# A change to a kernel

A Trainium2 kernel in raw Bass. Each change is traced through the code before it is run; then its result is given, and at the end why.

## The inputs

The reference program's inputs, by name, type and shape:

~~~text
x: float32 [6250, 256]
src: int32 [200000]
dst: int32 [200000]
L0_gnn_w1: float32 [256, 256]
L0_gnn_b1: float32 [256]
L0_gnn_g1: float32 [256]
L0_gnn_bt1: float32 [256]
L0_gnn_wg: float32 [512, 512]
L0_gnn_bg: float32 [512]
L0_gnn_gg: float32 [512]
L0_gnn_btg: float32 [512]
L0_gnn_w2: float32 [256, 512]
L0_gnn_b2: float32 [256]
L0_gnn_g2: float32 [256]
L0_gnn_bt2: float32 [256]
L0_ffn_Wr: float32 [256, 8]
L0_ffn_br: float32 [8]
L0_ffn_W1: float32 [8, 256, 256]
L0_ffn_b1: float32 [8, 256]
L0_ffn_g1: float32 [8, 256]
L0_ffn_be1: float32 [8, 256]
L0_ffn_m1: float32 [8, 256]
L0_ffn_v1: float32 [8, 256]
L0_ffn_W2: float32 [8, 256, 256]
L0_ffn_b2: float32 [8, 256]
L0_ffn_g2: float32 [8, 256]
L0_ffn_be2: float32 [8, 256]
L0_ffn_m2: float32 [8, 256]
L0_ffn_v2: float32 [8, 256]
L0_ffn_Wo: float32 [8, 256, 256]
L0_ffn_bo: float32 [8, 256]
~~~

## The kernel

This version passes the check below. Parts that the changes do not touch are left out, as marked.

~~~python
from contextlib import ExitStack
import numpy as np
import concourse.bass as bass
from concourse import mybir
F32 = mybir.dt.float32
F32R = mybir.dt.float32r
BF16 = mybir.dt.bfloat16
I32 = mybir.dt.int32
ALU = mybir.AluOpType
ACT = mybir.ActivationFunctionType
AXX = mybir.AxisListType.X
P = 128
N = 6250
C = 256
KC = C // P
E = 200000
NE = 8
NT = -(-N // P)
TPC = 7
NCH = NT // TPC
CW = TPC * P
NP = NT * P
TAIL = N - (NT - 1) * P
CUT = 512
PIECES = ((0, CUT), (CUT, CW - CUT))
LASTP = ((0, CUT), (CUT, CW - CUT - (NP - N)))
HW = CW // 2
NG = 7
# ... lines 29 to 34 stand in the diff
PSLOT = STEPS - NPE
PG = ROUNDS - 2
# ... lines 37 to 42 stand in the diff
HCOL = NG * NG
EPS = 1e-5
BN_EPS = 0.001
# ... lines 46 to 49 left out
EW = 3 * KC * C
PW = EW // 2
STEPN = NE * (NT // TPC)
assert NCH * TPC == NT and WIN * P >= E and (P - 1) * WIN < E and HR * HCOL >= WIN and HR == 4 * NE == PG and PG * NPE == P and SLOTS * NG == NT
class Plan:
# ... lines 55 to 58 left out
    def region(self, *names_sizes):
        at, out = self.base, {}
        for name, size in names_sizes:
            out[name] = at
            at += -(-size // 64) * 64
            assert at <= self.top, (name, at, self.top)
        return out, at
    def at(self, name, shape, dtype, offset):
        return self.nc.alloc_sbuf_tensor_at(name, shape, dtype, offset=offset)
def build(nc, io):
    ctx = ExitStack()
    with ctx:
        plan = Plan(nc)
        spare = []
        def sem(name):
            return spare.pop() if spare else ctx.enter_context(nc.semaphore(name))
        def wait(eng, s, value):
            eng.wait_ge(s, value)
        res_d = nc.dram_tensor("res_d", (NP, C), F32, kind="Internal").ap()
        runs = nc.dram_tensor("runs", (N + P * WIN, C), F32, kind="Internal").ap()
        wsp = nc.dram_tensor("wsp", (NE, P, 2 * EW), F32, kind="Internal").ap()
        srcT_d = nc.dram_tensor("srcT_d", (PG, NPE * P), F32, kind="Internal").ap()
        MAT = KC * NP * 4
        small = [("ident", P * 4), ("vecs", 2048), ("stats", 4 * 2 * NCH * 6 * 4), ("fine", 2048),
                 ("pos", NT * 4)]
# ... lines 84 to 151 left out
        def layer_stats(dve, arr, c, s_done):
# ... lines 153 to 158 left out
            dve.sem_inc(s_done, 1)
# ... lines 160 to 163 left out
        places = sub(free0, ("zT", MAT), ("gT", 2 * MAT), ("ring", 0), ("src", WIN * 4), ("pen", WIN * 4), ("oh", SLOTS * NPE * P * 4),
# ... lines 165 to 168 left out
        ring = plan.at("ring", [P, STEPS, C], F32, places["zT"])
        src_i = plan.at("src_i", [P, WIN], I32, places["src"])
        pen = plan.at("pen", [P, WIN], F32, places["pen"])
# ... lines 172 to 199 left out
        ones = plan.at("ones", [P, P], F32, p2["ones"])
# ... lines 201 to 206 left out
        nodeneg = plan.at("nodeneg", [P, NT], F32, p2["nodeneg"])
# ... lines 208 to 218 left out
        s_x = [sem(f"s_x{c}") for c in range(NCH)]
        s_vec, s_w1, s_rg, s_rb, s_dst = sem("s_vec"), sem("s_w1"), sem("s_rg"), sem("s_rb"), sem("s_dst")
        s_zero, s_idn, s_w1s, s_wh, s_wl, s_bb, s_sgn = (sem("s_" + k) for k in "zero idn w1s wh wl bb sgn".split())
        s_mv, s_sd, s_rs, s_h0, s_T, s_hi, s_lo = (sem("s_" + k) for k in "mv sd rs h0 T hi lo".split())
        s_Z, s_z, s_xr, s_store = sem("s_Z"), sem("s_z"), sem("s_xr"), sem("s_store")
        s_bnd, s_src = sem("s_bnd"), sem("s_src")
        s_bnv, s_bsd = sem("s_bnv"), sem("s_bsd")
# ... lines 226 to 233 left out
        def bn_moments(dve, blocks, s_var):
# ... lines 235 to 237 left out
            dve.sem_inc(s_var, 1)
# ... lines 239 to 250 left out
        def bn_sqrt(act, blocks, s_var, s_sqrt, nth):
            act.wait_ge(s_var, nth)
            act.activation(bsd[:, 0:blocks], bmv[:, 0:blocks, 1], ACT.Sqrt, bias=dv("eps")).then_inc(s_sqrt, 1)
        def rows(dram, c, last):
            return dram[bass.ds(c * CW, CW), :].rearrange("(t p) n -> p t n", p=P)
        with nc.Block() as block:
            @block.sync
            def _(sp):
                sp.dma_start(w1r[:], io["w1T"]).then_inc(s_w1, 16)
                sp.dma_start(rowg[:], io["rows"][0:1, :].rearrange("a n -> (a n)").partition_broadcast(P)).then_inc(s_rg, 16)
                sp.dma_start(x_all[:, 0:TPC, :], rows(io["x"], 0, False)).then_inc(s_x[0], 16)
                sp.dma_start(b1r[:], io["rows"][1:2, :].rearrange("a n -> (a n)").partition_broadcast(P)).then_inc(s_rb, 16)
                sp.dma_start(vecs[:, 0:nvec], io["vecs"]).then_inc(s_vec, 16)
                for c in range(1, NCH - 1):
                    sp.dma_start(x_all[:, c * TPC:(c + 1) * TPC, :], rows(io["x"], c, False)).then_inc(s_x[c], 16)
                a = (NCH - 1) * CW
                sp.wait_ge(s_zero, 1)
                sp.dma_start(x_all[:, NT - TPC:NT - 1, :],
                             io["x"][a:a + (TPC - 1) * P, :].rearrange("(t p) n -> p t n", p=P)).then_inc(s_x[NCH - 1], 16)
                sp.dma_start(x_all[0:TAIL, NT - 1, :], io["x"][N - TAIL:N, :]).then_inc(s_x[NCH - 1], 16)
# ... lines 271 to 284 left out
            def _(pool):
# ... lines 286 to 294 left out
                pool.memset(ones[:], 1.0).then_inc(s_idn, 1)
# ... lines 296 to 303 left out
                pool.tensor_tensor(x_all[:, 0:TPC, :], x_all[:, 0:TPC, :], h0c[:], ALU.add).then_inc(s_xr, 1)
                pool.wait_ge(s_src, 48)
            @block.scalar
            def _(act):
                def root(c):
                    act.wait_ge(s_mv, c + 1)
                    act.activation(sd1, mv1[:, :, 1], ACT.Sqrt, bias=dv("eps")).then_inc(s_sd, 1)
# ... lines 311 to 313 left out
                def hi(c):
                    act.wait_ge(s_T, c + 1)
                    act.activation(h0h[c % 2][:], psk(), ACT.Copy).then_inc(s_hi, 1)
                def z_out(c):
                    act.wait_ge(s_Z, c + 1)
                    act.activation(z_all(c).rearrange("p t n -> p (t n)"), banks(4, 4)[:, 0:TPC * C], ACT.Copy).then_inc(s_z, 1)
                act.wait_ge(s_w1s, 1)
                act.activation(w1h[:], w1r[:], ACT.Copy).then_inc(s_wh, 1)
# ... lines 322 to 339 left out
            def _(dve):
                dve.memset(x_all[96:P, NT - 1, :], 0.0).then_inc(s_zero, 1)
# ... lines 342 to 347 left out
                def norm(c):
# ... lines 349 to 354 left out
                    dve.sem_inc(s_rs, 1)
# ... lines 356 to 391 left out
                dve.sem_inc(s_w1s, 1)
# ... lines 393 to 415 left out
                dve.tensor_scalar(dv("sgn"), dv("sgn"), 2.0, -1.0, ALU.mult, ALU.add)
                dve.drain()
                dve.tensor_tensor(dv("tmp")[:, 0:2], dv("sgn"), vec("g1"), ALU.mult)
                for c in range(NCH - 2):
# ... lines 420 to 426 left out
                    elif c < 4:
                        digits(c - 1)
            @block.tensor
            def _(pe):
# ... lines 431 to 439 left out
                def mm(c):
# ... lines 441 to 443 left out
                    for t in range(TPC):
                        o, cols = banks(4, 4)[:, t * C:(t + 1) * C], slice(t * P, (t + 1) * P)
                        pe.matmul(o, one2[:], bb[:], start=True, stop=False)
                        r = three(pe, o, [((h0h[c % 2][:, k, cols], h0l[c % 2][:, k, cols]), (w1h[:, k, :], w1l[:, k, :])) for k in range(KC)],
# ... lines 448 to 454 left out
                    mm(c)
                    if c + 2 < NCH:
                        turn(c + 2)
# ... lines 458 to 467 stand in the diff
        war = plan.at("war", [P, KC, 512], F32, w["wa"])
        wbq = plan.at("wbq", [P, KC, 512], F32, w["wb"])
        wah = plan.at("wah", [P, KC, 512], F32R, w["wah"])
        wal = plan.at("wal", [P, KC, 512], F32R, w["wal"])
        zs = [plan.at(f"zs{j}", [P, 2, KC, CUT], F32R, at) for j, at in enumerate((w["zs0"], w["zs1"], w["wa"]))]
        w = sub(places["oh"], ("tailT", KC * P * 4), ("scan", KC * P * 4), ("fix", C * 4), ("rowx", 3 * P * 4))
        tailT = plan.at("tailT", [P, KC, P], F32, w["tailT"])
        scan = plan.at("scan", [P, KC, P], F32, w["scan"])
        fix = plan.at("fix", [P, C], F32, w["fix"])
# ... lines 477 to 492 stand in the diff
            for i in range(PG):
                body(i, i % 2, (i // 2, i % 2) if i < 2 * NE else None)
        def piece_of(n):
            a, w = PIECES[n % 2]
            return n // 2, a, w
        def turned(n):
# ... lines 499 to 504 stand in the diff
            @block.gpsimd
# ... lines 506 to 514 stand in the diff
                                                    ).then_inc(s_g[g], 16)
            @block.scalar
            def _(act):
                def picks_out(i):
                    two = (4, 2)[i % 2]
                    act.wait_ge(s_acc0, i + 1)
# ... lines 521 to 546 stand in the diff
                                   ids[:, bass.ds(h, 1), :].rearrange("p a n -> p (a n)"), ACT.Copy).then_inc(s_idp, 1)
                def body(i, h, piece):
                    hots(i, h, 0)
                    if i:
                        picks_out(i - 1)
                    if i < PG - 1:
                        if i:
                            wait(act, s_ohd, ND * i)
                        numbers(i + 1, 1 - h)
# ... lines 556 to 565 stand in the diff
                for c in range(NCH):
                    act.activation(z_hi(c), z_all(c), ACT.Copy).then_inc(s_zh, 1)
                bn_sqrt(act, KC, s_bnv, s_bsd, 1)
# ... lines 569 to 571 left out
                def columns(n, k):
                    act.wait_ge(s_tt, 4 * NCH + KC * n + k + 1)
                    _, _, w = piece_of(n)
                    for a in range(2):
                        r = act.activation(zs[n % 3][:, a, k, 0:w], ps[:, turned(n) + a, 0:w], ACT.Copy)
                    r.then_inc(s_tev, 1)
                def sums(n, m):
                    c, a, w = piece_of(n)
# ... lines 580 to 586 stand in the diff
                result(PG)
                act.wait_ge(s_wa, 32)
                act.wait_ge(s_wd, 1)
                for k in range(KC):
                    r = act.activation(wah[:, k, :], war[:, k, :], ACT.Copy, scale=dv("a1", k))
# ... lines 592 to 599 left out
            def _(sp):
                sp.wait_ge(s_srcS, 1)
                sp.dma_start(srcT_d.rearrange("g (s w) -> (g s) w", w=P), srcTs[:]).then_inc(s_srcD, 16)
                sp.wait_ge(s_srcD, 16)
# ... lines 604 to 621 stand in the diff
                        wait(sp, s_ids, 16 * i + 16)
                        if not first:
                            wait(sp, s_oha, NA * i)
# ... lines 625 to 648 stand in the diff
                    if k in GO:
# ... lines 650 to 663 stand in the diff
                    wait(dve, s_cnt, NG * i + g + 1)
                    at = HCOL * i + g * NG
                    dve.tensor_tensor(oh_lo[:], lo16[:, bass.ds(at, NG)].unsqueeze(2).to_broadcast([P, NG, P]),
                                      io_lo.unsqueeze(1).to_broadcast([P, NG, P]), ALU.is_equal)
                def high_hots(i, g):
                    at = HCOL * i + g * NG
                    dve.tensor_tensor(oh_hi[:], hi16[:, bass.ds(at, NG)].unsqueeze(2).to_broadcast([P, NG, NT]),
                                      io_hi.unsqueeze(1).to_broadcast([P, NG, NT]), ALU.is_equal).then_inc(s_oh, 1)
                def low(i):
                    wait(dve, s_xh, i + 1)
                    dve.scalar_tensor_tensor(out=part[:], in0=part[:], scalar=1.0, in1=part_hi[:].bitcast(F32),
                                             op0=ALU.mult, op1=ALU.subtract).then_inc(s_xl, 1)
                def row_low(c):
                    dve.wait_ge(s_zh, c + 1)
                    dve.tensor_tensor(z_lo(c), z_all(c), z_hi(c).bitcast(F32), ALU.subtract).then_inc(s_zl, 1)
                def z_stats(c, last):
                    for m in range(KC):
# ... lines 681 to 683 left out
                def body(i, h, piece):
                    first = isinstance(i, int) and i == 0
                    wait(dve, s_idp, i + 1)
                    for g in range(NG):
                        k = GO[g]
# ... lines 689 to 691 left out
                        one_hot(i, h, g, BD[0])
                        chain(i, k + 1)
                        one_hot(i, h, g, BD[1])
                        chain(i, k + 2)
                        one_hot(i, h, g, BD[2])
# ... lines 697 to 700 left out
                        for k in range(GO[g] + 5, GO[g + 1]):
# ... lines 702 to 704 left out
                        if g == 3 and piece is not None:
                            low(i)
                dve.tensor_copy(srcf[:].rearrange("p (g s) -> p g s", s=NPE),
                                src_i[:, STEPS:STEPS * (PG + 1)].rearrange("p (g s) -> p g s", s=STEPS)[:, :, PSLOT:STEPS]).then_inc(s_srcf, 1)
# ... lines 709 to 712 left out
                dve.tensor_copy(io_hi, iota[:, 0:NT])
                dve.tensor_scalar(nodeneg[:], node_i[:], -1.0, None, ALU.mult)
                dve.drain()
                dve.sem_inc(s_bnd, 1)
# ... lines 717 to 725 left out
                dve.tensor_tensor(dv("bgx"), vec("bg"), ps[:, 1, 256:256 + GM], ALU.add).then_inc(s_bgx, 1)
                dve.tensor_tensor(war[:], war[:], wbq[:], ALU.subtract).then_inc(s_wd, 1)
                dve.wait_ge(s_c1, 1)
                dve.tensor_copy(count, ps[:, 0, 0:NT]).then_inc(s_c2, 1)
# ... lines 730 to 764 left out
                dve.tensor_scalar(has[:, 0:1], node[:, 0:1], float(WIN), float(N - 1), ALU.mult, ALU.add)
                dve.drain()
                dve.tensor_tensor(has[:, 0:1], has[:, 0:1], first_len, ALU.add)
# ... lines 768 to 770 left out
                dve.sem_inc(s_c4, 1)
                for k in range(GO[3], STEPS):
                    chain(PG, k)
                for k in range(STEPS):
                    chain(PG + 1, k)
            @block.tensor
            def _(pe):
                def counts(t):
                    wait(pe, s_oh, t + 1)
                    for n in range(NG):
                        r = pe.matmul(ps[:, 0, 0:NT], oh_lo[:, n, :], oh_hi[:, n, :], start=False, stop=False, skip_group_check=True)
                    r.then_inc(s_cnt, 1)
                def turn_back(i):
                    two = (4, 2)[i % 2]
                    pe.wait_ge(s_accS, i + 1)
                    for b in range(NPE):
                        for k in range(KC):
                            r = pe.transpose(ps[:, two + b // 2, b % 2 * C + k * P:b % 2 * C + (k + 1) * P],
                                             accT[:, k, b * P:(b + 1) * P], ident[:])
                    r.then_inc(s_back, 1)
                def picked(i):
                    two = (4, 2)[i % 2]
                    if i >= 2:
                        wait(pe, s_pe, i - 1)
                    for g in range(0, NG):
                        if i == 0:
                            wait(pe, s_zl, g + 1)
                        counts(NG * i + g)
# ... lines 799 to 813 stand in the diff
                        r = pe.matmul(ps[:, two + k, 0:2], zr[:], zr[:, 0:2], start=False, stop=True, skip_group_check=True)
                    r.then_inc(s_acc0, 1)
# ... lines 816 to 822 stand in the diff
                            u = 4 * c + 2 * m + j
                            if u >= 2:
                                pe.wait_ge(s_tst, u - 1)
# ... lines 826 to 831 left out
                counts(NG * HR)
                turn_back(PG - 1)
                pe.matmul(ps[:, 0, 0:NT], zr[:], zr[:, 0:NT], start=False, stop=True, skip_group_check=True).then_inc(s_c1, 1)
                def columns(n, k):
                    c, a, w = piece_of(n)
                    if n == 2 and k == 0:
                        pe.wait_ge(s_pe, PG)
# ... lines 839 to 845 left out
                def sums(n, m):
# ... lines 847 to 851 left out
                    cols = slice(m * P, (m + 1) * P)
                    three(pe, ps[:, 4 + m, 0:w],
                          [((wah[:, k, cols], wal[:, k, cols]), (zs[n % 3][:, 0, k, 0:w], zs[n % 3][:, 1, k, 0:w])) for k in range(KC)],
# ... lines 855 to 866 left out
                pe.matmul(ps[:, 0, 128:128 + NT], ones[:], cnt[:, 0, :], start=True, stop=True).then_inc(s_c3, 1)
# ... lines 868 to 877 left out
        s_fg, s_fx = sem("s_fg"), sem("s_fx")
        with nc.Block() as block:
            @block.vector
            def _(dve):
# ... lines 882 to 898 left out
                for k in range(KC):
                    r = dve.tensor_tensor(tailT[:, k, 1:P], scan[:, k, 0:P - 1], take_pen[:, 0:P - 1], ALU.add)
# ... lines 901 to 905 left out
            def _(pe):
                for k in range(KC):
                    r = pe.transpose(ps[:, 4, k * P:(k + 1) * P], ring[:, STEPS - 1, k * P:(k + 1) * P], ident[:])
# ... lines 909 to 914 left out
            def _(pool):
                pool.indirect_dma_start(fix[:], None, runs, bass.IndirectOffsetOnAxis(ap=fixi[:], axis=0)).then_inc(s_fg, 16)
                pool.wait_ge(s_p2d, 1)
                pool.indirect_dma_start(runs, bass.IndirectOffsetOnAxis(ap=fixi[:], axis=0), fix[:], None).then_inc(s_fx, 16)
                pool.wait_ge(s_fx, 16)
        q = sub(places["ring"], ("w2h", 4 * C * 4), ("w2l", 4 * C * 4), ("wbh", KC * 512 * 4), ("wbl", KC * 512 * 4),
# ... lines 921 to 923 left out
        gm = plan.at("gm", [P, NT, C], F32, places["zT"])
# ... lines 925 to 930 left out
        s_wb, s_wbh, s_wbl, s_w2, s_w2h, s_w2l = sem("s_wb"), sem("s_wbh"), sem("s_wbl"), sem("s_w2"), sem("s_w2h"), sem("s_w2l")
        s_gm = [sem(f"s_gm{t}") for t in range(TPC)]
        s_T3, s_mh, s_ml, s_G, s_gev = (sem("s3_" + k) for k in "T mh ml G gev".split())
        with nc.Block() as block:
            @block.sync
            def _(sp):
                sp.dma_start(wbr[:], io["wgT"][:, KC:2 * KC, :]).then_inc(s_wb, 16)
                sp.dma_start(w2r[:], io["w2T"]).then_inc(s_w2, 16)
                sp.wait_ge(s_wb, 16)
                sp.wait_ge(s_w2, 16)
# ... lines 941 to 946 stand in the diff
                        pool.indirect_dma_start(gm[:, c * TPC + t, :], None, runs,
                                                bass.IndirectOffsetOnAxis(ap=pos_i[:, c * TPC + t:c * TPC + t + 1], axis=0)).then_inc(s_gm[t], 16)
            @block.scalar
            def _(act):
                act.wait_ge(s_wb, 16)
                act.activation(wbh[:], wbr[:], ACT.Copy).then_inc(s_wbh, 1)
                act.wait_ge(s_w2, 16)
                act.activation(w2h[:], w2r[:], ACT.Copy).then_inc(s_w2h, 1)
                for c in range(NCH):
                    for b, (a, w) in enumerate(PIECES):
                        act.wait_ge(s_T3, 2 * c + b + 1)
                        for k in range(KC):
                            r = act.activation(mh[:, c % 2, k, a:a + w], psk()[:, k, a:a + w], ACT.Copy, scale=dv("a1", k))
# ... lines 960 to 963 left out
            def _(dve):
                dve.sem_inc(s_gev, 2)
# ... lines 966 to 976 left out
                def g_out(c, m):
                    dve.wait_ge(s_G, 2 * (GM * c + m) + 2)
                    gs = gT[:, c, m, :]
                    dve.tensor_tensor(gs, banks(4 + 2 * (m % 2), 2)[:, 0:CW], gs, ALU.add).then_inc(s_gev, 1)
# ... lines 981 to 1014 left out
                dve.sem_inc(s_bnv, 1)
                bn_affine(dve, GM, vec("gg"), vec("btg"), dv("ag"), dv("cg"), s_bsd, 2)
            @block.tensor
            def _(pe):
                def turn(c):
                    for t0, t1 in ((0, 4), (4, TPC)):
# ... lines 1021 to 1024 left out
                        r.then_inc(s_T3, 1)
                def sums(c, m):
                    pe.wait_ge(s_gev, GM * c + m + 1)
                    cols = slice(m * P, (m + 1) * P)
# ... lines 1029 to 1051 left out
        s_u, s_up, s_uh, s_ul, s_O, s_oev, s_uk, s_ulk = (sem("s4_" + k) for k in "u up uh ul O oev uk ulk".split())
        NH = 2 * NCH
        with nc.Block() as block:
# ... lines 1055 to 1059 left out
            def _(act):
                def gelu(n, k):
                    c, j = n // 2, n % 2
                    return act.activation(u[:, j, k, :], gT[:, c, k, j * HW:(j + 1) * HW], ACT.Gelu_apprx_tanh,
                                          bias=dv("cg", k), scale=dv("ag", k))
                for k in range(GM):
                    gelu(0, k).then_inc(s_uk, 1)
                for n in range(1, NH):
# ... lines 1068 to 1073 left out
                    act.activation(uh[:, n % 2, 0:2, :], u[:, n % 2, 0:2, :], ACT.Copy).then_inc(s_uh, 1)
# ... lines 1075 to 1082 left out
            def _(dve):
                dve.sem_inc(s_ul, 2)
                dve.sem_inc(s_oev, 2)
# ... lines 1086 to 1106 left out
                dve.sem_inc(s_ul, 1)
# ... lines 1108 to 1114 left out
            def _(pe):
                pe.sem_inc(s_O, 2)
                for k in range(GM):
                    pe.wait_ge(s_ulk, k + 1)
                    for m in range(KC):
                        cols = slice(m * P, (m + 1) * P)
# ... lines 1121 to 1123 left out
                for n in range(1, NH):
# ... lines 1125 to 1127 left out
                    for m in range(KC):
                        cols = slice(m * P, (m + 1) * P)
# ... lines 1130 to 1137 left out
        fw = plan.at("fw", [P, 3, 2, 3, KC, C], F32R, q["fw"])
# ... lines 1139 to 1146 left out
        h2h = plan.at("h2h", [P, KC, CW], F32R, q["h2h"])
        h2l = plan.at("h2l", [P, KC, CW], F32R, q["h2l"])
# ... lines 1149 to 1159 left out
        s_wr, s_z, s_v, s_V, s_x1, s_mv2, s_sd2, s_hn, s_N, s_nh, s_nl, s_L, s_lg, s_LT, s_lc, s_sub, s_exp, s_w = (
            sem("s5_" + k) for k in "wr z v V x1 mv2 sd2 hn N nh nl L lg LT lc sub exp w".split())
        s_sh, s_sl, s_wT, s_wTs, s_B, s_y0, s_wrh, s_wrl, s_bos, s_bol, s_bo, s_fsd, s_fs = (
            sem("s5_" + k) for k in "sh sl wT wTs B y0 wrh wrl bos bol bo fsd fs".split())
        s_mm, s_ev, s_hl6, s_acc, s_l3, s_outx = (sem("s6_" + k) for k in "mm ev hl acc l3 outx".split())
        s_res = [sem(f"s5_res{k}") for k in range(3)]
        s_rx = [ctx.enter_context(nc.semaphore(f"s5_rx{k}")) for k in range(3)]
        s_fw = [sem(f"s6_fw{k}") for k in range(3)]
        s_out = [sem(f"s6_out{k}") for k in range(3)]
# ... lines 1169 to 1176 left out
        with nc.Block() as block:
            @block.sync
            def _(sp):
                def residual(c):
                    sp.dma_start(y[:, c % 3, :, :], rows(res_d, c, False)).then_inc(s_res[c % 3], 16)
                def weights(n):
                    sp.dma_start(fw[:, n % 3, :, :, :, :].rearrange("p a j k n -> p (a j k n)").bitcast(F32), wsp[n % NE]).then_inc(s_fw[n % 3], 16)
                residual(0)
                sp.dma_start(wr[:], io["Wr"]).then_inc(s_wr, 16)
                sp.dma_start(br[:], io["br"]).then_inc(s_wr, 16)
# ... lines 1187 to 1191 left out
                for j in range(3):
                    sp.dma_start(bo[j * SLOT:j * SLOT + NE, :], io["bo"]).then_inc(s_bo, 16)
                for n in range(STEPN):
                    c, e = divmod(n, NE)
                    if c < LAST and e == NE - 1:
                        sp.wait_ge(s_acc, TPC * (n + 1))
                        sp.dma_start(rows(io["out"], c, False), y[:, c % 3, :, :]).then_inc(s_out[c % 3], 16)
# ... lines 1199 to 1206 left out
                sp.dma_start(io["out"][a:a + 4 * P, :].rearrange("(t p) n -> p t n", p=P), y[:, LAST % 3, 0:4, :]).then_inc(s_outx, 16)
# ... lines 1208 to 1210 left out
                sp.dma_start(io["out"][N - TAIL:N, :], y[0:TAIL, LAST % 3, TPC - 1, :]).then_inc(s_outx, 16)
# ... lines 1212 to 1215 left out
            def _(pool):
                pool.memset(bo[:], 0.0).then_inc(s_z, 1)
                pool.memset(stack[:].bitcast(F32), 0.0).then_inc(s_z, 1)
                for c in range(1, NCH):
                    pool.wait_ge(s_res[c % 3], 16 * (c // 3 + 1))
                    if c < NCH - 1:
                        pool.dma_start(y[:, c % 3, :, :], rows(io["x"], c, False), accum_op=ALU.add).then_inc(s_rx[c % 3], 16)
                    else:
                        a = c * CW
                        pool.dma_start(y[:, c % 3, 0:TPC - 1, :], io["x"][a:a + (TPC - 1) * P, :].rearrange("(t p) n -> p t n", p=P),
                                       accum_op=ALU.add).then_inc(s_rx[c % 3], 16)
                        pool.dma_start(y[0:TAIL, c % 3, TPC - 1, :], io["x"][N - TAIL:N, :], accum_op=ALU.add).then_inc(s_rx[c % 3], 16)
# ... lines 1228 to 1230 left out
            def _(act):
# ... lines 1232 to 1237 left out
                def root(c):
                    act.wait_ge(s_mv2, c + 1)
                    act.activation(sd1, mv1[:, :, 1], ACT.Sqrt, bias=dv("eps")).then_inc(s_sd2, 1)
                def norm_hi(c, h):
                    t0, t1 = BHALF[h]
                    act.wait_ge(s_N, 2 * c + h + 1)
                    act.activation(hnh[:, c % 2, :, t0 * P:t1 * P], ps[:, 6:8, 0:(t1 - t0) * P], ACT.Copy).then_inc(s_nh, 1)
                def logits_out(c):
                    act.wait_ge(s_L, c + 1)
                    act.activation(lgT[:], banks(6, 2)[0:NE, 0:CW], ACT.Identity, bias=br[:]).then_inc(s_lg, 1)
# ... lines 1248 to 1250 left out
                def stack_hi(c):
# ... lines 1252 to 1255 left out
                    act.activation(stack[:, :, SLOT:SLOT + NE], w3(c), ACT.Copy).then_inc(s_sh, 1)
                def turned(c):
# ... lines 1258 to 1260 left out
                    act.activation(wT[:], banks(6, 2)[0:KSTACK, 0:CW], ACT.Copy).then_inc(s_wTs, 1)
                def evac(l, layer, e, hi):
                    sc, bi = (("fs1", "fc1"), ("fs2", "fc2"))[layer]
                    for m in range(KC):
# ... lines 1265 to 1267 left out
                        act.activation(av[:, m, :], block_banks(m), ACT.Relu, bias=dv(bi, 2 * e + m), scale=dv(sc, 2 * e + m)).then_inc(s_ev, 1)
                        act.drain()
                        act.activation(hi[:, m, :], av[:, m, :], ACT.Copy).then_inc(s_ev, 1)
                act.activation(dv("fsd"), vecs[:, off["v1"][0]:off["v1"][0] + 32], ACT.Sqrt, bias=dv("epsb")).then_inc(s_fsd, 1)
                v_in(0)
                act.wait_ge(s_wr, 32)
                act.activation(wrh[:], wr[:], ACT.Copy).then_inc(s_wrh, 1)
# ... lines 1275 to 1283 left out
                act.activation(bos[:], bo[:], ACT.Copy).then_inc(s_bos, 1)
# ... lines 1285 to 1309 left out
            def _(dve):
                def x_one(c, h):
# ... lines 1312 to 1319 left out
                    dve.tensor_tensor(yh, cols67((t1 - t0) * C), yh, ALU.add).then_inc(s_x1, 1)
                def measure(c):
# ... lines 1322 to 1328 left out
                    dve.sem_inc(s_mv2, 1)
# ... lines 1330 to 1362 left out
                def bias_in(c, h):
# ... lines 1364 to 1367 left out
                    dve.tensor_tensor(yh, cols67((t1 - t0) * C), yh, ALU.add).then_inc(s_y0, 1)
# ... lines 1369 to 1372 left out
                def weighted(n, i):
                    c, e = divmod(n, NE)
                    dve.wait_ge(s_l3, n * NPAIR + i + 1)
                    for t in range(*PAIRS[i]):
                        yt = y[:, c % 3, t, :]
                        dve.scalar_tensor_tensor(out=yt, in0=ps[:, 4 + i % 2, (t % 2) * C:(t % 2 + 1) * C],
                                                 scalar=wv[:, c % 2, t * NE + e:t * NE + e + 1], in1=yt,
                                                 op0=ALU.mult, op1=ALU.add).then_inc(s_acc, 1)
# ... lines 1381 to 1392 left out
                dve.sem_inc(s_fs, 1)
# ... lines 1394 to 1446 left out
            def _(pe):
# ... lines 1448 to 1495 left out
                def bias(c, h):
# ... lines 1497 to 1504 left out
                        r = pe.matmul(banks(6, 2)[:, (t - t0) * C:(t - t0 + 1) * C], wT[:, t * P:(t + 1) * P], bos[:], start=True, stop=True)
                    r.then_inc(s_B, 1)
                def layer(n, j, m, src_h, src_l):
# ... lines 1508 to 1514 stand in the diff
                    c, e = divmod(n, NE)
                    pe.wait_ge(s_fw[n % 3], 16 * (n // 3 + 1))
                    pe.wait_ge(s_nl, 2 * c + 2)
# ... lines 1518 to 1525 left out
                def L3(n):
                    pe.wait_ge(s_hl6, 4 * n + 4)
                    b = n % 3
                    for i, (t0, t1) in enumerate(PAIRS):
                        if i >= 2:
                            pe.wait_ge(s_acc, n * TPC + PAIRS[i - 2][1])
                        elif n:
                            pe.wait_ge(s_acc, (n - 1) * TPC + PAIRS[i + 2][1])
                        for t in range(t0, t1):
# ... lines 1535 to 1543 stand in the diff
                turn_n(0, 0)
                turn_n(0, 1)
                L1(0)
                logits(0)
                for n in range(STEPN):
# ... lines 1549 to 1565 left out
                    if e == 2:
                        bias(c, 0)
# ... lines 1568 to 1570 left out
                    if e == 2:
                        bias(c, 1)
VECS = [("b1", 2), ("g1", 2), ("bt1", 2), ("bg", 4), ("gg", 4), ("btg", 4), ("b2", 2), ("g2", 2), ("bt2", 2),
        ("fb1", 16), ("fg1", 16), ("fbe1", 16), ("fm1", 16), ("v1", 16), ("v2", 16), ("fb2", 16), ("fg2", 16), ("fbe2", 16), ("fm2", 16)]
def kernel(**inputs):
# ... lines 1576 to 1578 left out
    def cols(v):
# ... lines 1580 to 1587 left out
    data = {
        "x": a["x"], "src": a["src"], "dst": a["dst"],
        "vecs": np.concatenate([cols(named[n]) for n, _ in VECS], axis=1),
        "rows": np.stack([named["g1"].reshape(-1), named["b1"].reshape(-1)]),
        "w1T": blocks(a[g + "w1"].T), "wgT": blocks(a[g + "wg"].T), "w2T": blocks(a[g + "w2"].T),
        "Wr": blocks(a[f + "Wr"]), "br": a[f + "br"].reshape(NE, 1), "bo": a[f + "bo"],
# ... lines 1594 to 1596 left out
    io = {k: nc.dram_tensor("in_" + k, v.shape, I32 if v.dtype.kind == "i" else F32, kind="ExternalInput").ap() for k, v in data.items()}
    io["out"] = nc.dram_tensor("out", (N, C), F32, kind="ExternalOutput").ap()
# ... lines 1599 to 1601 left out
~~~

## The check

Each version is built for the chip and then run in the instruction-level simulator with its race detector on. The run must end, and the outputs must be finite and agree with the reference within bounds. A version can fail by a data race, a semaphore race, a deadlock, NaN or inf, wrong values, a read of memory that it has not written, or a refusal by the build. The simulator fills memory that was never written with NaN and refuses most reads of bytes that still belong to an earlier tile.

## Change 1, to the kernel above

~~~diff
--- before.py
+++ after.py
@@ -29,6 +29,9 @@
 GS = (7, 7, 7, 7, 6, 6, 6)
 GO = tuple(sum(GS[:g]) for g in range(NG + 1))
 STEPS = GO[NG]
+SG = (0, 2, 4, 6, 7)
+NS = len(SG) - 1
+SO = tuple(GO[g] for g in SG)
 ROUNDS = 34
 WIN = ROUNDS * STEPS
 NPE = 4
@@ -37,6 +40,7 @@
 SLOTS = 7
 BD = (1, 3, 5)
 BA = (0, 2, 4, 6)
+FREED = (1, 1, 1, 2, 2, 3, 3)
 GM = 4
 LASTW = E - (P - 1) * WIN
 HR = 32
@@ -458,10 +462,12 @@
         oh = plan.at("oh", [P, SLOTS, NPE * P], F32R, places["oh"])
         ids = plan.at("ids", [P, 2, NPE * P], F32, p2["ids"])
         srcf = plan.at("srcf", [P, PG * NPE], F32, places["part_hi"] + P * 4)
-        part = plan.at("part", [P, PW], F32, places["part"])
+        accT = plan.at("accT", [P, KC, NPE * P], F32, places["part"])
+        part = plan.at("part", [P, PW], F32, places["part"] + 4096)
         part_hi = plan.at("part_hi", [P, PW], F32R, places["part_hi"])
+        both = plan.at("both", [P, 2, PW], F32, places["part"] + 4096)
         srcTs = plan.at("srcTs", [P, P], F32, places["part"])
-        accT = plan.at("accT", [P, KC, NPE * P], F32, places["part"] + PW * 4)
+        assert places["part_hi"] == places["part"] + 4096 + PW * 4 and KC * NPE * P * 4 == 4096
         w = sub(places["oh"], ("wa", KC * 512 * 4), ("wb", KC * 512 * 4), ("wah", KC * 512 * 4), ("wal", KC * 512 * 4),
                 ("zs0", 2 * KC * CUT * 4), ("zs1", 2 * KC * CUT * 4))
         assert w["zs1"] + 2 * KC * CUT * 4 <= p2["ids"] and 2 * KC * CUT * 4 == 2 * KC * 512 * 4
@@ -477,16 +483,16 @@
         rowx = plan.at("rowx", [P, 3, P], F32, w["rowx"])
         fixi = plan.at("fixi", [P, 1], I32, p2["fixi"])
         s_g = [sem(f"s_g{k}") for k in range(NG)]
-        s_st = [sem(f"s_st{k}") for k in range(NG)]
+        s_st = [sem(f"s_st{k}") for k in range(NS)]
         s_ids, s_ch, s_oh, s_cnt = sem("s_ids"), sem("s_ch"), sem("s_oh"), sem("s_cnt")
         s_accS, s_back = sem("s_accS"), sem("s_back")
-        s_ohd, s_oha, s_ohf, s_ab, s_pe, s_acc0, s_idp = sem("s_ohd"), sem("s_oha"), sem("s_ohf"), sem("s_ab"), sem("s_pe"), sem("s_acc0"), sem("s_idp")
+        s_ohd, s_oha, s_ohf, s_pe, s_acc0, s_idp = sem("s_ohd"), sem("s_oha"), sem("s_ohf"), sem("s_pe"), sem("s_acc0"), sem("s_idp")
         s_tt, s_tst, s_tev, s_zh, s_zl, s_srcf, s_srcT, s_srcS, s_srcD = sem("s_tt"), sem("s_tst"), sem("s_tev"), sem("s_zh"), sem("s_zl"), sem("s_srcf"), sem("s_srcT"), sem("s_srcS"), sem("s_srcD")
         s_row, s_c1, s_c2, s_c3, s_c4, s_c5, s_c6, s_c7, s_p2d = (sem(f"s_c{k}_") for k in range(9))
         s_wa, s_wd, s_bgx, s_bgxp, s_wah, s_wal, s_A, s_aev = (sem("s2_" + k) for k in "wa wd bgx bgxp wah wal A aev".split())
         s_part, s_xh, s_xl, s_xs = sem("s_part"), sem("s_xhi"), sem("s_xlo"), sem("s_xst")
         NPIECE = 2 * NCH
-        ND, NA = NG * len(BD), NG * len(BA)
+        ND, NA, NF = NG * len(BD), 2 * NG, 3 * NG
         def run_rows(step, n):
             return runs[N:, :].rearrange("(p w) n -> p (w n)", w=WIN)[:, bass.ds(step * C, n * C)]
         def rounds(body):
@@ -499,6 +505,10 @@
             return 4 if n < 2 else 2
         def by_pool(i, g):
             return GS[g] - (NPE if g == NG - 1 and 1 <= i <= PG else 0)
+        def begun(i, j):
+            return 2 * (NS * i + j) + 1
+        def ended(i, j):
+            return 2 * (NS * i + j) + 2
         def gathered(i, g):
             return 16 * sum(by_pool(j, g) for j in range(i + 1))
         with nc.Block() as block:
@@ -506,9 +516,10 @@
             def _(pool):
                 for i in range(ROUNDS):
                     for g in range(NG):
-                        if i:
-                            pool.wait_ge(s_st[g], 16 * i)
-                            pool.wait_ge(s_ch, STEPS * (i if g == NG - 1 else i - 1) + GO[g + 1] % STEPS + 1)
+                        if i and g in SG:
+                            j = SG.index(g)
+                            pool.wait_ge(s_st[j], 16 * i)
+                            pool.wait_ge(s_ch, begun(i - 1, j + 1))
                         for k in range(GO[g], GO[g] + by_pool(i, g)):
                             pool.indirect_dma_start(ring[:, k, :], None, runs[0:N, :],
                                                     bass.IndirectOffsetOnAxis(ap=src_i[:, STEPS * i + k:STEPS * i + k + 1], axis=0)
@@ -521,26 +532,25 @@
                     act.activation(accT[:].rearrange("p k n -> p (k n)"), banks(two, 2), ACT.Copy).then_inc(s_accS, 1)
                 def result(i):
                     two = (4, 2)[(i - 1) % 2]
-                    act.wait_ge(s_st[NG - 1], 16 * i)
-                    act.wait_ge(s_ch, STEPS * i + 1)
+                    act.wait_ge(s_st[NS - 1], 16 * i)
+                    act.wait_ge(s_ch, begun(i, 0))
                     act.wait_ge(s_back, i)
                     act.activation(ring[:, PSLOT:STEPS, :].rearrange("p s n -> p (s n)"), banks(two, 2), ACT.Copy).then_inc(s_pe, 1)
                 def distance(i, h, g, v):
-                    wait(act, s_ohf, NT * i + SLOTS * g + v + 1)
-                    act.activation(oh[:, v, :], ids[:, bass.ds(h, 1), :].rearrange("p a n -> p (a n)"), ACT.Abs,
-                                   bias=nodeneg[:, bass.ds(SLOTS * g + v, 1)]).then_inc(s_ab, 1)
-                def one_hot(i, g, j, v):
-                    wait(act, s_ab, NA * i + len(BA) * g + j + 1)
-                    act.activation(oh[:, v, :], oh[:, v, :].bitcast(F32), ACT.Relu, bias=ones[:, 0:1], scale=-1.0).then_inc(s_oha, 1)
+                    wait(act, s_ohf, NF * i + 3 * g + FREED[v])
+                    act.activation(oh[:, v, :], ids[:, h, :], ACT.Abs, bias=nodeneg[:, SLOTS * g + v:SLOTS * g + v + 1])
+                def one_hot(v):
+                    return act.activation(oh[:, v, :], oh[:, v, :].bitcast(F32), ACT.Relu, bias=ones[:, 0:1], scale=-1.0)
                 def high(i):
                     wait(act, s_part, 16 * i + 16)
                     act.activation(part_hi[:], part[:], ACT.Copy).then_inc(s_xh, 1)
                 def hots(i, h, g):
-                    distance(i, h, g, BA[0])
-                    for j in range(1, len(BA)):
+                    for j in (0, 2):
                         distance(i, h, g, BA[j])
-                        one_hot(i, g, j - 1, BA[j - 1])
-                    one_hot(i, g, len(BA) - 1, BA[-1])
+                        distance(i, h, g, BA[j + 1])
+                        act.drain()
+                        one_hot(BA[j])
+                        one_hot(BA[j + 1]).then_inc(s_oha, 1)
                 def numbers(i, h):
                     wait(act, s_ids, 16 * i + 16)
                     act.activation(ps[:, bass.ds(6 + h, 1), :].rearrange("p a n -> p (a n)"),
@@ -556,10 +566,11 @@
                     hots(i, h, 1)
                     if piece is not None:
                         high(i)
-                    hots(i, h, 2)
+                    for g in range(2, 5):
+                        hots(i, h, g)
                     if i:
                         result(i)
-                    for g in range(3, NG):
+                    for g in range(5, NG):
                         hots(i, h, g)
                 act.wait_ge(s_srcT, 1)
                 act.activation(srcTs[:], ps[:, 6, 0:P], ACT.Copy).then_inc(s_srcS, 1)
@@ -580,7 +591,7 @@
                     act.wait_ge(s_A, GM * n + m + 1)
                     act.activation(gT[:, c, m, a:a + w], ps[:, 4 + m, 0:w], ACT.Identity, bias=dv("bgx", m)).then_inc(s_aev, 1)
                 picks_out(PG - 1)
-                act.wait_ge(s_xs, 32 * 2 * NE)
+                act.wait_ge(s_xs, 16 * 2 * NE)
                 for n in range(2):
                     for k in range(KC):
                         columns(n, k)
@@ -604,18 +615,17 @@
                 def columns(i, h):
                     sp.dma_start(ids[:, bass.ds(h, 1), :].rearrange("p a n -> p (a n)"),
                                  srcT_d[bass.ds(i, 1), :].rearrange("a n -> (a n)").partition_broadcast(P)).then_inc(s_ids, 16)
-                def store(i, g):
-                    wait(sp, s_ch, STEPS * i + GO[g + 1])
-                    sp.dma_start(run_rows(STEPS * i + GO[g], GS[g]),
-                                 ring[:, GO[g]:GO[g + 1], :].rearrange("p s n -> p (s n)")).then_inc(s_st[g], 16)
+                def store(i, j):
+                    wait(sp, s_ch, ended(i, j))
+                    sp.dma_start(run_rows(STEPS * i + SO[j], SO[j + 1] - SO[j]),
+                                 ring[:, SO[j]:SO[j + 1], :].rearrange("p s n -> p (s n)")).then_inc(s_st[j], 16)
                 def fetch(i, q, h):
                     if i:
-                        wait(sp, s_xs, 32 * i)
+                        wait(sp, s_xs, 16 * i)
                     sp.dma_start(part[:], io["Wx"][q, :, h * PW:(h + 1) * PW]).then_inc(s_part, 16)
                 def keep(i, q, h):
                     wait(sp, s_xl, i + 1)
-                    for a, t in ((0, part_hi[:].bitcast(F32)), (1, part[:])):
-                        sp.dma_start(wsp[q, :, a * EW + h * PW:a * EW + (h + 1) * PW], t).then_inc(s_xs, 16)
+                    sp.dma_start(wsp[q].rearrange("p (a n) -> p a n", a=2)[:, :, h * PW:(h + 1) * PW], both[:]).then_inc(s_xs, 16)
                 def body(i, h, piece):
                     first = isinstance(i, int) and i == 0
                     if not (isinstance(i, int) and i == PG - 1):
@@ -625,24 +635,24 @@
                         columns(i + 1, 1 - h)
                     if piece is not None:
                         fetch(i, *piece)
-                    for g in range(NG):
-                        store(i, g)
-                        if g == 4 and piece is not None:
+                    for j in range(NS):
+                        store(i, j)
+                        if j == 2 and piece is not None:
                             keep(i, *piece)
                 columns(0, 0)
                 with nc.allow_non_contiguous_dma(reason="127 single elements, once"):
                     sp.dma_start(rowi[0:1, 0:P - 1], bass.AP(io["dst"].tensor, WIN - 1, [[0, 1], [WIN, P - 1]])).then_inc(s_row, 16)
                     sp.dma_start(rowi[0:1, P:2 * P - 1], bass.AP(io["dst"].tensor, WIN, [[0, 1], [WIN, P - 1]])).then_inc(s_row, 16)
                 rounds(body)
-                sp.wait_ge(s_xs, 32 * 2 * NE)
+                sp.wait_ge(s_xs, 16 * 2 * NE)
                 sp.wait_ge(s_acc0, PG)
                 sp.dma_start(war[:], io["wgT"][:, 0:KC, :]).then_inc(s_wa, 16)
                 sp.dma_start(wbq[:], io["wgT"][:, KC:2 * KC, :]).then_inc(s_wa, 16)
                 for i in (PG, PG + 1):
-                    for g in range(NG):
-                        store(i, g)
-                for g in range(NG):
-                    sp.wait_ge(s_st[g], 16 * ROUNDS)
+                    for j in range(NS):
+                        store(i, j)
+                for j in range(NS):
+                    sp.wait_ge(s_st[j], 16 * ROUNDS)
             @block.vector
             def _(dve):
                 def chain(i, k):
@@ -650,14 +660,15 @@
                         dve.wait_ge(s_g[GO.index(k)], gathered(i, GO.index(k)))
                     if k == PSLOT and 1 <= i <= PG:
                         dve.wait_ge(s_pe, i)
-                    if STEPS * i + k:
-                        dve.wait_ge(s_ch, STEPS * i + k)
+                    dve.drain()
                     before = k - 1 if k else (0 if i == 0 else STEPS - 1)
-                    dve.scalar_tensor_tensor(out=ring[:, k, :], in0=ring[:, before, :],
-                                             scalar=pen[:, STEPS * i + k:STEPS * i + k + 1], in1=ring[:, k, :],
-                                             op0=ALU.add, op1=ALU.max).then_inc(s_ch, 1)
+                    r = dve.scalar_tensor_tensor(out=ring[:, k, :], in0=ring[:, before, :],
+                                                 scalar=pen[:, STEPS * i + k:STEPS * i + k + 1], in1=ring[:, k, :],
+                                                 op0=ALU.add, op1=ALU.max)
+                    if k in SO or k + 1 in SO:
+                        r.then_inc(s_ch, 1)
                 def one_hot(i, h, g, v):
-                    wait(dve, s_ohf, NT * i + SLOTS * g + v + 1)
+                    wait(dve, s_ohf, NF * i + 3 * g + FREED[v])
                     dve.tensor_scalar(oh[:, v, :], ps[:, bass.ds(6 + h, 1), :].rearrange("p a n -> p (a n)"),
                                       nodef[:, SLOTS * g + v:SLOTS * g + v + 1], None, ALU.is_equal).then_inc(s_ohd, 1)
                 def low_hots(i, g):
@@ -799,15 +810,16 @@
                         for v in range(SLOTS):
                             if v in BD:
                                 wait(pe, s_ohd, ND * i + len(BD) * g + BD.index(v) + 1)
-                            else:
-                                wait(pe, s_oha, NA * i + len(BA) * g + BA.index(v) + 1)
+                            elif BA.index(v) % 2 == 0:
+                                wait(pe, s_oha, NA * i + 2 * g + BA.index(v) // 2 + 1)
                             for k in range(KC):
                                 cols = slice(k * P, (k + 1) * P)
                                 pe.matmul(ps[:, two + k, :], z_hi(g)[:, v, cols], oh[:, v, :], start=g == 0 and v == 0, stop=False,
                                           skip_group_check=True)
                                 r = pe.matmul(ps[:, two + k, :], z_lo(g)[:, v, cols], oh[:, v, :], start=False,
                                               stop=False, skip_group_check=True)
-                            r.then_inc(s_ohf, 1)
+                            if v + 1 == SLOTS or FREED[v + 1] > FREED[v]:
+                                r.then_inc(s_ohf, 1)
                         if g == 1 and i:
                             turn_back(i - 1)
                     for k in range(KC):
@@ -816,7 +828,7 @@
                 pe.wait_ge(s_srcf, 1)
                 pe.transpose(ps[:, 6, 0:P], srcf[:], ident[:]).then_inc(s_srcT, 1)
                 pe.matmul(ps[:, 0, 0:NT], zr[:], zr[:, 0:NT], start=True, stop=False, skip_group_check=True)
-                pe.sem_inc(s_ohf, SLOTS)
+                pe.sem_inc(s_ohf, 3)
                 for c in range(NCH):
                     for m in range(KC):
                         for j, (a, w) in enumerate(PIECES):
@@ -941,6 +953,8 @@
             @block.gpsimd
             def _(pool):
                 for c in range(NCH):
+                    if c >= 2:
+                        pool.wait_ge(s_T3, 2 * (c - 1))
                     for t in range(TPC):
                         if c:
                             pool.wait_ge(s_gm[t], 16 * c)
@@ -1508,7 +1522,7 @@
                     cols = slice(m * P, (m + 1) * P)
                     for b, (a, w) in enumerate(PIECES):
                         r = three(pe, ps[:, 2 * m + b, 0:w],
-                                  [((fw[:, n % 3, 0, j, k, cols], fw[:, n % 3, 1, j, k, cols]), (src_h[:, k, a:a + w], src_l[:, k, a:a + w]))
+                                  [((fw[:, n % 3, 1, j, k, cols], fw[:, n % 3, 0, j, k, cols]), (src_h[:, k, a:a + w], src_l[:, k, a:a + w]))
                                    for k in range(KC)], True, True)
                     r.then_inc(s_mm, 1)
                 def L1(n):
@@ -1535,9 +1549,9 @@
                             st = slice(t * P, (t + 1) * P)
                             o = ps[:, 4 + i % 2, (t % 2) * C:(t % 2 + 1) * C]
                             for k in range(KC):
-                                pe.matmul(o, h2h[:, k, st], fw[:, b, 0, 2, k, :], start=k == 0, stop=False)
-                                pe.matmul(o, h2l[:, k, st], fw[:, b, 0, 2, k, :], start=False, stop=False)
-                                r = pe.matmul(o, h2h[:, k, st], fw[:, b, 1, 2, k, :], start=False, stop=k == KC - 1)
+                                pe.matmul(o, h2h[:, k, st], fw[:, b, 1, 2, k, :], start=k == 0, stop=False)
+                                pe.matmul(o, h2l[:, k, st], fw[:, b, 1, 2, k, :], start=False, stop=False)
+                                r = pe.matmul(o, h2h[:, k, st], fw[:, b, 0, 2, k, :], start=False, stop=k == KC - 1)
                         r.then_inc(s_l3, 1)
                 turn_v(0, 0)
                 turn_v(0, 1)
~~~

### Trace

1. Hunks in order.
- Constants: `SG`, `NS`=4, `SO`, `FREED`.
- Layout: `accT` to `places["part"]`, `part` up by 4096 bytes, new `both` over `part` and `part_hi`.
- Semaphores: four `s_st`, no `s_ab`, `NA`=14, `NF`=21; helpers `begun`, `ended`.
- Pool gathers: waits only for groups in `SG`.
- ACT: `result`, `distance`, `one_hot`, `hots`; `result(i)` moves after group 4; `s_xs` total halved.
- SP: four stores a round, one `keep` DMA.
- DVE: `chain` uses `drain()`, with fewer `s_ch` increments; `one_hot` uses `NF`.
- PE: fewer `s_oha` waits and `s_ohf` increments; initial increment 3.
- Third phase: a pool wait on `s_T3`.
- Experts: `fw` halves swapped in `layer` and `L3`.

2. Chain counts. `GS` gives `GO`=(0,7,14,21,28,34,40,46), so `SO`=(0,14,28,40,46). `if k in SO or k + 1 in SO` is true for k=0,13,14,27,28,39,40,45: eight a round. `begun(0,0)`=1 (k=0), `ended(0,0)`=2 (k=13), `begun(0,1)`=3 (k=14), `ended(0,3)`=8 (k=45). Round 33 ends at 272. Also `begun(i-1,4)`=8i+1=`begun(i,0)`. All agree with the increments.

3. Does the drain replace the removed wait? Chain k reads `ring[:, before, :]`, written by the previous chain step, perhaps with no other DVE instruction between. The Trainium skill warns that the automatic pipeline flush does not make a same-engine read-after-write safe. Here `dve.drain()` is an explicit instruction that waits for the engine to go idle, and it stands directly before each chain instruction, after any semaphore wait. The k=13 increment therefore also covers the writes of k=0..12. Closed by `dve.drain()`.

4. Can a gather overwrite a slot still in use? Round 1, g=0 waits `s_st[0]`>=16 and `s_ch`>=`begun(0,1)`=3. Chain 14 has finished reading slot 13, and store 0 has read slots 0..13. Group 1 (slots 7..13) issues later on the same pool queue, behind that wait. For g=2 the wait is `begun(0,2)`, covering slots 14..27; g=4 covers 28..39. g=6 waits `begun(1,0)`=9: chain(1,0) has read slot 45. That chain needs only group 0 of round 1, which the pool issued earlier, so no cycle forms. The last round, i=33, has the same shape.

5. Can increments from different rounds satisfy an `s_g` or `s_st` wait? A new g=1 gather follows chain 14 of the old round, and chain 7 had already waited on `s_g[1]`; g=6 follows the next round's chain 0. A new store j needs chain steps that consume gathers issued after the pool's wait on `s_st[j]`. ACT also waits on `s_st[3]` in `result(i)`, and store(i,3) needs chain 45, after chain 42 waited `s_pe`. Ordered.

6. `result(i)` writes slots 42..45. It waits store(i-1,3), `begun(i,0)` and `s_back`>=i. Pool leaves those slots out through `by_pool`=2 for rounds 1..32. Does moving it past groups 3 and 4 deadlock? Group 4 on ACT needs PE to finish group 3, and PE needs DVE one-hots through group 3. DVE first blocks on `s_pe` at k=42 in group 6, after those. `turn_back(i-1)` sits after g=1 on PE. No cycle closes. For i=32, `result(PG)` is still called after the round loop.

7. Slot freeing. Increments fall after v=2, 4 and 6, where `FREED[v+1] > FREED[v]` or the slot is last. After the initial 3, group g-1 of round i reaches 21i+3g+`FREED[v]` once slot v is used. First trip: group 0 needs at most 3, available from `pe.sem_inc(s_ohf, 3)`. Group 1, v=0 needs 4, the increment after v=2. Round 1, group 0, v=6 needs 24=3+21. Matmuls complete in program order by the Trainium skill, so one increment covers the earlier slots. Correct.

8. ACT one-hots. Two distances to different slots, a drain, then two in-place Relus; the second increments `s_oha`. PE at v=0 waits 14i+2g+1 and at v=4 waits 14i+2g+2. Slots 2 and 6 have no wait of their own. They are the instruction carrying the increment; the uncounted one is the older of the pair, on a queue that the Trainium skill calls strict FIFO. Covered. SP's `wait(sp, s_oha, NA * i)` equals 14 times i, all hots of the preceding rounds, before `ids` is overwritten. The plain index `h` is an integer, because `rounds` calls `body(i, i % 2, ...)`, and `ids[:, h, :]` is [128,512] like `oh[:, v, :]`.

9. Layout. `PW`=768, so `part` takes 3072 bytes at +4096, and the assert puts `part_hi` at +7168, making `both` contiguous. The old extent was also 3072+4096=7168 bytes. The declaration of `places` is left out, so whether the assert holds is not printed. `srcTs` now overlaps `accT` instead of `part`. Can `picks_out(0)` overwrite it while its DMA reads? `picks_out(0)` waits `s_acc0`, which needs hot rows from `ids`; their DMA `columns(0, 0)` follows `sp.wait_ge(s_srcD, 16)`. Ordered. `accT` rewrites follow the `s_back` wait in the previous round's `result`.

10. Weights. fetch(i) waits 16i on `s_xs`, one DMA per kept piece; the last total is 256. `high(i)` waits the fetch, so the old `part_hi` has been stored. `keep` waits `s_xl`, which DVE raises after `s_xh`, so both halves are written. The destination slice and `both` are both [128,2,768], F32. Plane 0 is now low, plane 1 high. `layer` takes index 1 as high and 0 as low; all three matmuls of `L3` swap too. `weights(n)` copies both planes whole. Values agree.

11. SP order. In body i, `columns(i+1)` waits on ACT round i-1; stores of i-1 are already issued, so the gathers feeding DVE in that round do not depend on it. `keep` after store j=2 waits `low`, done in DVE group 3, before chain 39. No cycle.

12. Third phase. For c=2 the pool waits `s_T3`>=2, both pieces of turn(0); for c=6, 10. PE's turn(c-2) needs gathers of chunk c-2, issued earlier. The waits inside `turn` are left out, but the printed ACT evacuation reads only weights, turned chunks and the scale `a1`. `gm` has a place per chunk, so this wait orders no overwrite.

13. Left-out lines could mention `s_ch` or `s_xs`, yet an unchanged old count is not shown anywhere. Four fewer semaphores are requested at this point; how `spare` is refilled is left out.

14. No fault followed from the printed lines. The riskiest new access is the chain's read of the preceding ring slot without its semaphore, closed by `dve.drain()`; next is the ungated odd-group gather, closed by `begun(i - 1, j + 1)` with `s_st[j]`. The forecast is a pass, with residual risk in the hidden aliases and semaphore reuse.

Verdict before the run: it passes the check (chance of passing: 83 in 100).

### Result

The version read memory that it had not written, or went out of bounds.

~~~text
RuntimeError: Attempt to read data for sbuf tensor both_1056 (id: 53) accessed memory that's potentially conflicting with
  - part_1054 (line 71, 
~~~

## Trying a fix

The message refuses a read through `both_1056` because its bytes may conflict with `part_1054`; the rest is cut. Its line 71 belongs to that tensor: old line 67, the `return` in `Plan.at`, plus four added lines. In round 0 `fetch` fills `part`, `high` writes `part_hi` and `low` rewrites `part`. Then `keep` reads all the bytes through `both[:]`, a third allocation that nothing wrote. Step 9 proved the addresses contiguous, but contiguity does not carry the written state between tensors. The change's new `both` and its use in `keep` set this off. The repair must give writers and reader one tensor. Making `part` and `part_hi` views of `both` keeps the single DMA. `both` takes F32R, so only casts to F32 are needed. `srcTs` and `accT` are each read under the name that wrote them.

~~~diff
--- before.py
+++ after.py
@@ -464,7 +464,7 @@
         srcf = plan.at("srcf", [P, PG * NPE], F32, places["part_hi"] + P * 4)
         accT = plan.at("accT", [P, KC, NPE * P], F32, places["part"])
-        part = plan.at("part", [P, PW], F32, places["part"] + 4096)
-        part_hi = plan.at("part_hi", [P, PW], F32R, places["part_hi"])
-        both = plan.at("both", [P, 2, PW], F32, places["part"] + 4096)
+        both = plan.at("both", [P, 2, PW], F32R, places["part"] + 4096)
+        part = both[:, 0, :].bitcast(F32)
+        part_hi = both[:, 1, :]
         srcTs = plan.at("srcTs", [P, P], F32, places["part"])
         assert places["part_hi"] == places["part"] + 4096 + PW * 4 and KC * NPE * P * 4 == 4096
@@ -626,5 +626,5 @@
                 def keep(i, q, h):
                     wait(sp, s_xl, i + 1)
-                    sp.dma_start(wsp[q].rearrange("p (a n) -> p a n", a=2)[:, :, h * PW:(h + 1) * PW], both[:]).then_inc(s_xs, 16)
+                    sp.dma_start(wsp[q].rearrange("p (a n) -> p a n", a=2)[:, :, h * PW:(h + 1) * PW], both[:].bitcast(F32)).then_inc(s_xs, 16)
                 def body(i, h, piece):
                     first = isinstance(i, int) and i == 0
~~~

Every write of the two planes and the read in `keep` now name the same tensor, so the refusal should go. Addresses, the 6144 bytes, plane order and semaphore counts stay as they were. The new risks are `[:]` applied to a view and left-out uses of `part` or `part_hi` that expect a tensor. The run stopped early, so a later fault in the slot frees, the third phase or the experts may still show. A pass is likely. Chance of passing: 81 in 100.

The patched version passed the check.

The pass confirms that writing and reading both planes as views of `both` lifts the refusal; the patched version was not run on a chip. It quiets the check: addresses, DMAs and waits stay the same. The forecast's "Every write of the two planes" is false: `srcf` also writes inside plane 1, before `high` overwrites it. Nothing of the change is given up. Two DMAs in `keep`, as before the change, would serve but lose the merge.

## Why change 1 failed

The deciding rule comes from the check: bytes belong to the tensor that last wrote them, and most reads under another tensor's name, this DMA's read of its source among them, are refused even at the same address. Before the change, `keep` sent `part_hi` and `part` in two DMAs, each under the name that its writer used.

By the code only the checker objects. `fetch`, `high` and `low` are chained by `s_part` and `s_xh`, and `keep` waits on `s_xl`. The same bytes would be read either way on a chip (not run).

The trace in hindsight. Step 10 failed, on ground prepared in step 9. Step 9 added the extents, found `both` contiguous, and stopped at the address. Step 10 then said "so both halves are written", which is true of the bytes but does not make them readable as `both`.

The printed code of the failing version has a single use of `both[:]`, as a DMA source, and none as a destination. Asking who writes under the name `both` would have settled it. Step 14 therefore erred in finding no fault in the printed lines and in leaving the risk to hidden aliases: the alias that failed is printed.

Step 8 also argues loosely: the Trainium skill calls ScalarE's queue strict FIFO, which does not by itself state that the first Relu of a pair has completed its write when the second increments `s_oha`. The patched version keeps that single increment, and it passes the check. The counts hold on recounting: 8 `s_ch` increments a round, 272 in all, and 256 on `s_xs`.

To carry over. When a change merges transfers by declaring a new tensor over existing ones, check that the last writes of all the bytes read go through that tensor or a view of it; matching offsets and semaphores do not satisfy a checker that tracks bytes by tensor.
